# A change to a kernel

A Trainium2 kernel in raw Bass. Each change is traced through the code before it is run; then its result is given, and at the end why.

## The inputs

From the reference program:

~~~python
kernel_name = 'mk_gnn_ffn_d1_gnn_r8_6a3e82'
~~~

The reference program's inputs, by name, type and shape:

~~~text
x: float32 [6250, 256]
src: int32 [200000]
dst: int32 [200000]
edge_attr_16: float32 [200000, 16]
edge_attr_4: float32 [200000, 4]
L0_gnn_W_n: float32 [256, 256]
L0_gnn_attn_l: float32 [8, 32, 4]
L0_gnn_attn_r: float32 [8, 32, 4]
L0_gnn_attn_m: float32 [8, 16, 4]
L0_ffn_router_w: float32 [8, 256]
L0_ffn_w1: float32 [8, 682, 256]
L0_ffn_w2: float32 [8, 256, 682]
L0_ffn_w3: float32 [8, 682, 256]
~~~

## The kernel

This version passes the check below. Parts that the changes do not touch are left out, as marked.

~~~python
import concourse.bass as bass
from concourse import mybir
from contextlib import ExitStack
F32 = mybir.dt.float32
I32 = mybir.dt.int32
BF16 = mybir.dt.bfloat16
ALU = mybir.AluOpType
ACT = mybir.ActivationFunctionType
AX = mybir.AxisListType
ds = bass.ds
P = 128
NODES, DIM = 6250, 256
# ... lines 13 to 15 left out
EXPERTS, HID = 8, 682
SLOPE, LN_EPS = 0.2, 1e-5
BLOCKS = -(-NODES // P)
LAST = NODES - (BLOCKS - 1) * P
ROWS = BLOCKS * P
EP, COLS = 125, 1600
# ... lines 22 to 24 left out
RC = 4 + T + F
# ... lines 26 to 29 left out
NI = 16
BT = NI * G
QUADS = NI // QI
BATCHES = -(-((EDGES + BLOCKS * (ITEM - 1)) // ITEM + 1) // NI)
ITEMS = BATCHES * NI
# ... lines 35 to 39 left out
KC = DIM // P
HCH = -(-HID // P)
HLAST = HID - (HCH - 1) * P
HALF = HID // 2
W13 = 2 * HID
TILES = (2 * NODES + EXPERTS * (P - 1)) // P
CAP = ROWS + P
SPARE = EXPERTS * (CAP + P)
# ... lines 48 to 53 stand in the diff
SUM_LAG = 20
ADD_LAG = 21
assert ROUNDS * 2 == BATCHES and EP * COLS == EDGES and PAD >= ITEM + 1 and NI * HEADS == P
BC = 7
GROUPS = BLOCKS // BC
EARLY = 5
assert BLOCKS % BC == 0 and TILES % BC == 0
class Steps:
    def __init__(self, eng, sem):
        self.eng, self.sem, self.base, self.n = eng, sem, 0, 0
# ... lines 64 to 70 left out
    def __call__(self, ins):
        ins.then_inc(self.sem, 1)
        self.n += 1
        if self.per is None:
            self.base += 1
            self.n = 0
            self.eng.wait_ge(self.sem, self.base)
        else:
            self.eng.wait_ge(self.sem, self.i * self.per + (self.start - self.first * self.per + self.n))
def wait_apart(eng, sem, value, tick):
    eng.wait_ge(sem, value)
# ... lines 82 to 93 left out
def node_view(dram):
    return dram.rearrange("(b p) d -> p b d", p=P)
def gnn_moe_kernel(nc, x, src, dst, edge16, edge4, w_n, attn_l, attn_r, attn_m, router_w, w1, w2, w3, out):
    def dram(name, shape, dt=F32):
        return nc.dram_tensor(name, shape, dt, kind="Internal").ap()
    table = dram("table", (ROWS, FD))
    rec_d = dram("rec_d", (EDGES + PAD, RC))
# ... lines 101 to 107 stand in the diff
    with ExitStack() as ctx:
        in_steps = []
        def sem(name, lasting=False):
            handle = nc.alloc_semaphore(name=name)
            if not lasting:
                in_steps.append(handle)
            return handle
# ... lines 115 to 118 left out
        def sb(stack, name, shape, dt=F32):
            return stack.enter_context(nc.sbuf_tensor(name, shape, dt))
        def ps(stack, name, shape):
            return stack.enter_context(nc.psum_tensor(name, shape, F32))
        dve_step, act_step, pool_step = (sem(n, lasting=True) for n in ("dve_step", "act_step", "pool_step"))
        dve_steps = Steps(nc.vector, dve_step)
        tick = sem("tick", lasting=True)
        ident = sb(ctx, "ident", [P, P])
# ... lines 127 to 134 stand in the diff
        work = acc[:, :, :, :].rearrange("p b h d -> p (b h d)")
        taken = [0]
        def take(n, count):
            at = [work[:, taken[0] + c * n:taken[0] + (c + 1) * n] for c in range(count)]
            taken[0] += n * count
            assert taken[0] <= (BLOCKS + 1) * PW
            return at
        edges_ctx = ctx.enter_context(ExitStack())
# ... lines 143 to 148 stand in the diff
        pen = sb(start_ctx, "pen", [P, COLS])
        junk = sb(start_ctx, "junk", [P, COLS])
        thr = sb(start_ctx, "thr", [P, BLOCKS])
        cnt = sb(start_ctx, "cnt", [P, BLOCKS + 1])
        cnt_ok = sem("cnt_ok")
        with ExitStack() as st:
            xall = sb(st, "xall", [P, BLOCKS, DIM])
            wall = sb(st, "wall", [P, KC, DIM + 2 * HT])
            wn_t = sb(st, "wn_t", [P, KC, DIM])
            bd = sb(st, "bd", [P, KC, 2, HT])
# ... lines 159 to 167 left out
            xt = sb(st, "xt", [P, 2, KC, P])
            xn = sb(st, "xn", [P, 2, DIM])
            fo = sb(st, "fo", [P, 2, FD])
            ps_w = ps(st, "ps_w", [P, 512])
            ps_t = [ps(st, f"ps_t{i}", [P, 512]) for i in range(2)]
            ps_f = [ps(st, f"ps_f{i}", [P, 512]) for i in range(2)]
            src_in, pen_ok, rec_zero, pad_zero, pad_ok, rec_ok = map(sem, ("src_in", "pen_ok", "rec_zero", "pad_zero", "pad_ok", "rec_ok"))
            chunk_in, rec_out = ([sem(f"{n}{u}") for u in range(2)] for n in ("chunk_in", "rec_out"))
            ident_zero, consts, x_in, w_in, dst_in, dst_none = map(
                sem, ("ident_zero", "consts", "x_in", "w_in", "dst_in", "dst_none"))
            pads, wt_ps, wt_sb, wlr_ps, wall_ok = map(sem, ("pads", "wt_ps", "wt_sb", "wlr_ps", "wall_ok"))
            stats_ok, var_ok, std_ok, xn_ok, xt_ps, xt_sb = map(sem, ("stats_ok", "var_ok", "std_ok", "xn_ok", "xt_ps", "xt_sb"))
            f_ps, f_sb = sem("f_ps"), sem("f_sb")
            f_out = [sem("f_out0"), sem("f_out1")]
            with nc.Block() as block:
                @block.gpsimd
                def _(pool):
# ... lines 185 to 194 left out
                    pool.memset(ident[:, :], 0.0).then_inc(ident_zero, 1)
# ... lines 196 to 201 left out
                    pool.affine_select(out=ident[:, :], in_=ident[:, :], compare_op=ALU.not_equal, fill=1.0,
# ... lines 203 to 205 left out
                def _(sp):
# ... lines 207 to 218 left out
                    def load_chunk(c, u):
                        for tile, edge in ((e16_st[u], edge16), (e4_st[u], edge4)):
                            f = edge.shape[1]
                            for part_of in SPREAD:
                                sp.dma_start(tile[part_of, :], edge.rearrange("(p t) f -> p (t f)", p=EP)[part_of, ds(c * (CHUNK * f), CHUNK * f)]).then_inc(chunk_in[u], 16)
                    def store_chunk(c, u):
                        sp.wait_ge(rec_ok, c + 1)
                        for part_of in SPREAD:
                            sp.dma_start(rec_d[0:EDGES, :].rearrange("(p t) c -> p (t c)", p=EP)[part_of, ds(c * (CHUNK * RC), CHUNK * RC)],
                                         rec_o[u][part_of, :]).then_inc(rec_out[u], 16)
                    def store_rows(b, u):
                        sp.wait_ge(f_sb, b + 1)
                        sp.dma_start(table[ds(b * P, P), :], fo[:, u, :]).then_inc(f_out[u], 16)
# ... lines 232 to 254 left out
                def _(act):
                    act.wait_ge(dve_step, 2)
                    for h in range(HEADS):
                        k, r = (h * HDIM) // P, (h * HDIM) % P
                        for s, a in enumerate((attn_l, attn_r)):
# ... lines 260 to 266 left out
                    act.copy(wn_t[:, 0, :], ps_w[:, 0:DIM])
                    act.copy(wn_t[:, 1, :], ps_w[:, DIM:2 * DIM]).then_inc(wt_sb, 1)
                    act.wait_ge(wlr_ps, 1)
                    for k in range(KC):
                        act.copy(wall[:, k, DIM:DIM + 2 * HT], ps_t[k][:, 0:2 * HT])
                    act.copy(rt[:, :, :], ps_f[0][:, 0:KC * EXPERTS].rearrange("p (k e) -> p k e", k=KC)).then_inc(wall_ok, 1)
                    act.wait_ge(var_ok, 1)
                    act.activation(rstd[:, :], mv[:, :, 1], ACT.Sqrt, bias=eps[:, 0:1]).then_inc(std_ok, 1)
                    def copy_xt(b, u):
                        act.wait_ge(xt_ps, b + 1)
                        act.copy(xt[:, u, :, :], ps_t[u][:, 0:KC * P].rearrange("p (k n) -> p k n", k=KC)).then_inc(xt_sb, 1)
# ... lines 278 to 280 left out
                    def pack(j, u):
# ... lines 282 to 285 left out
                        to = rec_o[u][0:EP, :].rearrange("p (t c) -> p t c", c=RC)
                        act.copy(to[:, :, 0], src_sb[0:EP, ds(c * CHUNK, CHUNK)])
                        act.copy(to[:, :, 1], dst_sb[0:EP, ds(c * CHUNK + 1, CHUNK)])
                        act.copy(to[:, :, 2], pen[0:EP, ds(c * CHUNK, CHUNK)])
                        act.copy(to[:, :, 4:4 + T], e4_st[u][0:EP, :].rearrange("p (t f) -> p t f", f=T))
                        act.copy(to[:, :, 4 + T:RC], e16_st[u][0:EP, :].rearrange("p (t f) -> p t f", f=F)).then_inc(rec_ok, 1)
# ... lines 292 to 311 left out
                def _(dve):
# ... lines 313 to 322 left out
                    def count(b):
                        dve.tensor_scalar(junk[:, :], dst_sb[:, 1:COLS + 1], thr[:, ds(b, 1)], 0.0, ALU.is_lt, ALU.add,
                                          accum_out=cnt[:, ds(b + 1, 1)]).then_inc(cnt_ok, 1)
# ... lines 326 to 329 left out
                    with dve.Fori(0, BLOCKS // BC) as c:
                        for j in range(BC):
                            dve.bn_stats(flat(stats[:, ds(c * BC + j, 1), :]), flat(xall[:, ds(c * BC + j, 1), :])).then_inc(stats_ok, 1)
# ... lines 333 to 336 left out
                    def norm(b, u):
                        dve.tensor_scalar(xn[:, u, :], flat(xall[:, ds(b, 1), :]), mv[:, ds(b, 1), 0],
                                          rstd[:, ds(b, 1)], ALU.subtract, ALU.mult).then_inc(xn_ok, 1)
                    def rows_out(b, u):
# ... lines 341 to 344 left out
                        dve.tensor_copy(er[:, ds(b, 1), :], ps_f[u][:, DIM + HT:DIM + 2 * HT].unsqueeze(1)).then_inc(f_sb, 1)
# ... lines 346 to 366 left out
                def _(pe):
                    pe.wait_ge(consts, 5)
                    pe.wait_ge(w_in, 16 * 26)
                    for k in range(KC):
                        for m in range(KC):
                            last = pe.transpose(ps_w[:, k * DIM + m * P:k * DIM + (m + 1) * P],
                                                wall[:, m, k * P:(k + 1) * P], ident[:, :])
                    last.then_inc(wt_ps, 1)
                    for k in range(KC):
                        pe.transpose(ps_f[0][:, k * EXPERTS:(k + 1) * EXPERTS], rt_rows[:, k * P:(k + 1) * P],
                                     ident[0:EXPERTS, 0:EXPERTS])
                    pe.wait_ge(wt_sb, 1)
                    for m in range(KC):
                        for k in range(KC):
                            last = pe.matmul(ps_t[m][:, 0:2 * HT], wn_t[:, k, m * P:(m + 1) * P],
                                             bd[:, k, :, :].rearrange("p s h -> p (s h)"), start=(k == 0), stop=(k == KC - 1))
                    last.then_inc(wlr_ps, 1)
                    pe.wait_ge(wall_ok, 1)
                    def turn(b, u):
                        pe.wait_ge(xn_ok, b + 1)
                        for k in range(KC):
                            last = pe.transpose(ps_t[u][:, k * P:(k + 1) * P],
                                                xn[:, u, k * P:(k + 1) * P], ident[:, :])
                        last.then_inc(xt_ps, 1)
                    def project(u):
                        for k in range(KC):
                            last = pe.matmul(ps_f[u][:, 0:DIM + 2 * HT], xt[:, u, k, :], wall[:, k, :],
                                             start=(k == 0), stop=(k == KC - 1))
                        last.then_inc(f_ps, 1)
                    turn(0, 0)
                    turn(1, 1)
                    for u in range(2):
                        pe.wait_ge(xt_sb, u + 1)
                        turn(2 + u, u)
                        project(u)
                    with pe.Fori(2, BLOCKS - 3, 2) as b:
                        for u in range(2):
                            pe.wait_ge(xt_sb, b + (u + 1))
                            turn(b + (2 + u), u)
                            pe.wait_ge(f_sb, b + (u - 1))
                            project(u)
                    for b in range(BLOCKS - 3, BLOCKS):
                        pe.wait_ge(xt_sb, b + 1)
                        if b + 2 < BLOCKS:
                            turn(b + 2, b % 2)
                        pe.wait_ge(f_sb, b - 1)
                        project(b % 2)
        with ExitStack() as st:
            steps_k = sb(st, "steps_k", [P, ITEMS])
            tri = sb(st, "tri", [P, BLOCKS])
            w_iota = sb(st, "w_iota", [P, ITEMS])
            se = sb(st, "se", [BLOCKS, 2])
            nblk = sb(st, "nblk", [BLOCKS, 1])
            nit = sb(st, "nit", [BLOCKS, 1])
            cend = sb(st, "cend", [BLOCKS, 1])
# ... lines 422 to 430 stand in the diff
            blk_f = sb(st, "blk_f", [1, ITEMS])
            ps_wt = [ps(st, f"ps_wt{i}", [P, 1024]) for i in range(2)]
            b_const, se_ps, nit_ok, cend_ps, passed_ok, blk_ps, blk_ok, list_ps, blk_out, base_in = map(
                sem, ("b_const", "se_ps", "nit_ok", "cend_ps", "passed_ok", "blk_ps", "blk_ok", "list_ps", "blk_out", "base_in"))
# ... lines 435 to 453 stand in the diff
                    sp.dma_start(base[:, :], blk_d.partition_broadcast(P)).then_inc(base_in, 16)
                    with sp.Fori(0, EXPERTS // 2) as i:
# ... lines 456 to 466 stand in the diff
                @block.gpsimd
                def _(pool):
                    pool.memset(tri[:, :], 1.0).then_inc(pool_step, 1)
                    pool.wait_ge(pool_step, 1)
                    pool.affine_select(out=tri[:, :], in_=tri[:, :], compare_op=ALU.is_ge, fill=0.0, base=0,
                                       pattern=[[1, BLOCKS]], channel_multiplier=-1).then_inc(b_const, 1)
                    pool.iota(w_iota[:, :], pattern=[[1, ITEMS]], base=0, channel_multiplier=0,
                              allow_small_or_imprecise_dtypes=True).then_inc(b_const, 1)
                    for u in range(2):
                        pool.memset(w2o[u][:, HCH - 1, :], 0.0).then_inc(out_free[u], 1)
# ... lines 477 to 489 stand in the diff
                    dve.wait_ge(b_const, 2)
                    dve.wait_ge(se_ps, 1)
                    dve_steps(dve.tensor_copy(se[:, :], ps_c[0:BLOCKS, 0:2]))
                    dve_steps(dve.tensor_tensor(nblk[:, :], se[:, 1:2], se[:, 0:1], ALU.subtract))
# ... lines 494 to 501 left out
                    for g in range(2):
                        dve_steps(dve.tensor_scalar(blk_f[:, g * HI:(g + 1) * HI], ps_b[0:1, g * 512:g * 512 + HI], float(P), None, ALU.mult))
                        last = dve.tensor_copy(blk_i[:, g * HI:(g + 1) * HI], ps_b[0:1, g * 512:g * 512 + HI])
# ... lines 505 to 510 left out
                    dve_steps(dve.memset(start_i[:, ITEMS:ITEMS + NI], EDGES))
                    dve_steps(dve.tensor_scalar(start_i[:, 0:ITEMS], start_f[:, :], float(EDGES), None, ALU.min))
                @block.tensor
                def _(pe):
# ... lines 515 to 522 left out
                    last.then_inc(blk_ps, 1)
                    pe.wait_ge(blk_ok, 1)
                    for g in range(2):
                        last = pe.matmul(ps_b[0:1, g * 512:g * 512 + HI], dq[:, :], passed[:, g * HI:(g + 1) * HI], start=True, stop=True)
                    last.then_inc(list_ps, 1)
# ... lines 528 to 534 stand in the diff
                                for o, w, rows in outs:
                                    k = rows.shape[0]
                                    last = pe.transpose(tile[0:w, o:o + k], rows, ident[0:k, 0:k])
                                last.then_inc(turned, 1)
                @block.scalar
                def _(act):
                    act.sem_inc(turned_sb, 2)
                    with act.Fori(0, EXPERTS // 2) as i:
                        for u in range(2):
                            act.wait_ge(out_free[u], i + 1)
# ... lines 545 to 561 stand in the diff
            rows = [sb(st, f"rows{w}", [P, BT, FD]) for w in range(2)]
            idx = [sb(st, f"idx{w}", [P, BT], I32) for w in range(2)]
            rec = [sb(st, f"rec{w}", [P, BT, RC]) for w in range(2)]
            prep_f = [sb(st, f"prep_f{w}", [P, P]) for w in range(2)]
            rel_b = sb(st, "rel_b", [BT, P], BF16)
# ... lines 567 to 597 left out
            ps_e16 = ps(st, "ps_e16", [P, 512])
            ps_p = ps(st, "ps_p", [P, 512])
            ps_term = [ps(st, f"ps_term{u}", [P, 512]) for u in range(2)]
            ps_acc = [ps(st, f"ps_acc{u}", [P, 512]) for u in range(2)]
            ps_x = ps(st, "ps_x", [P, 512])
            ps_l = ps(st, "ps_l", [P, 512])
# ... lines 604 to 616 left out
            (prep_ok, stored, prep_ps, rows_ok, idx_ok, taken_ok, rel_ok, first_ok, far_ok, item_made, e16_ps, e16_sb, term_ps, term_used, scored, xs_ps,
             ends_ok, ends_ps, linked, carry_ps, tops_ok, back_ps, less_max, p_ok, exp_ok, less_ok, scale_ok, rescaled, msg_ok, square_ok, hot_ok,
             acc_done, added, e3_const) = map(sem, (
# ... lines 620 to 622 left out
            pen_ok = sem("pen_turned")
            rec_in, dst_row_in, pen_in = ([sem(f"{n}{w}") for w in range(2)] for n in ("rec_in", "dst_row_in", "pen_in"))
            gathered = [sem(f"gathered{q}") for q in range(2 * QUADS)]
# ... lines 626 to 643 left out
            def is_item(i, at):
                return not isinstance(i, int) or 0 <= i * (2 * NI) + at < ITEMS
# ... lines 646 to 659 left out
            with nc.Block() as block:
                @block.sync
                def _(sp):
                    def load_records(batch, w):
                        for u in range(NI):
                            k0 = sp.value_load(start_i[0:1, ds(batch * NI + u, 1)], min_val=0, max_val=EDGES)
                            sp.dma_start(of_item(rec[w], u).rearrange("p j c -> p (j c)"),
                                         rec_d[ds(k0, ITEM), :].rearrange("(p j) c -> p (j c)", j=G)).then_inc(rec_in[w], 16)
# ... lines 668 to 708 left out
                def _(pe):
                    def turn_e16(i, at, s, r):
# ... lines 711 to 713 left out
                        pe.transpose(ps_e16[:, 0:P], e16[s // QUADS][:, s % QUADS * QT:(s % QUADS + 1) * QT, :].rearrange("p t f -> p (t f)"),
                                     ident[:, :]).then_inc(e16_ps, 1)
# ... lines 716 to 721 left out
                    def right_terms(i, at, s, u):
                        b = pe.value_load(blk_i[0:1, ds(i * (2 * NI) + (at * QI + u), 1)], min_val=0, max_val=BLOCKS)
                        for j in range(G):
                            t = u * G + j
                            last = pe.matmul(ps_term[s % 2][:, t * HT:(t + 1) * HT], hot_t[s % 2][:, t, :], flat(er[:, ds(b, 1), :]),
# ... lines 727 to 740 left out
                    def turn_scores(i, w):
                        after(pe, less_max, batches(i, w, 1))
                        wait_apart(pe, scored, batches(i, w, 1, 1), tick)
                        for j in range(G):
                            last = pe.transpose(in_tile(x_at, j), score[:, j, :, :].rearrange("p i h -> p (i h)"), ident[:, :])
# ... lines 746 to 756 left out
                    def back(i, w):
                        wait_apart(pe, tops_ok, batches(i, w, 1, 1), tick)
                        for j in range(G):
                            last = pe.transpose(back_at[:, j * P:(j + 1) * P], in_tile(top_t[:, :], j), ident[:, :])
                        last.then_inc(back_ps, 1)
                    def turn_prep(i, w):
                        after(pe, less_ok, batches(i, w, 1))
                        wait_apart(pe, prep_ok, batches(i, w, 1, 3), tick)
                        pe.transpose(prep_at, prep_f[w][:, :], ident[:, :]).then_inc(prep_ps, 1)
# ... lines 766 to 785 left out
                def _(act):
                    def copy_e16(i, at, s):
# ... lines 788 to 790 left out
                        act.copy(e16_t[s % 2][:, :], ps_e16[:, 0:P]).then_inc(e16_sb, 1)
# ... lines 792 to 823 left out
                    def turn_penalties(i, w):
                        act.wait_ge(pen_in[w], i * 16 + 16)
                        after(act, tops_ok, batches(i, w, 1))
                        act.copy(pen_t[:, 0:ITEM].rearrange("q (p j) -> q p j", j=G),
                                 pen_in_rows[:, :].rearrange("q (j p) -> q p j", j=G)).then_inc(pen_ok, 1)
                    def unpack(i, w):
# ... lines 830 to 832 left out
                        act.copy(mask[w][:, :, :], rec[w][:, :, RC - F - T:RC - F])
                        act.copy(e16[w][:, :, :], rec[w][:, :, RC - F:RC]).then_inc(taken_ok, 1)
# ... lines 835 to 860 left out
                def _(dve):
# ... lines 862 to 866 left out
                    heads_of = ident[:, :].rearrange("p (i h) -> p h i", h=HEADS)
                    items_of = ident[:, :].rearrange("p (i h) -> p i h", h=HEADS)
# ... lines 869 to 871 left out
                    step(dve.tensor_copy(head_sel_t[:, :, :], ident[:, 0:HEADS].unsqueeze(1).to_broadcast([P, NI, HEADS])))
# ... lines 873 to 878 left out
                    def prepare(i, w):
                        dve.wait_ge(rec_in[w], i * (16 * NI) + 32 * NI)
                        after(dve, prep_ps, batches(i, w, 1, 1))
                        of_items = base[:, ds(batches(i, w, NI, 2 * NI), NI)]
# ... lines 883 to 926 left out
                    def link(i, w):
# ... lines 928 to 934 left out
                        dve.tensor_scalar(drop_d[:, :], ident[:, 0:HEADS], drop[:, :], None, ALU.mult).then_inc(linked, 1)
# ... lines 936 to 956 left out
                    def add(i, at, m):
                        k1 = i * (2 * NI) + (at + 1)
                        b = dve.value_load(blk_i[0:1, ds(i * (2 * NI) + at, 1)], min_val=0, max_val=BLOCKS)
                        so_far = acc[:, ds(b, 1), :, :].rearrange("p a h d -> p (a h) d")
# ... lines 961 to 1000 left out
                    all_slots(slot, dve, step)
        edges_ctx.close()
        clear_sems()
        w13 = sb(ctx, "w13", [P, EXPERTS, KC * W13])
# ... lines 1005 to 1011 stand in the diff
            row = [sb(st, f"row{r}", [P, BC, RW]) for r in range(RING)]
            inv = sb(st, "inv", [P, BLOCKS, HEADS])
            stats = sb(st, "stats2", [P, BC, 6])
            mv = sb(st, "mv2", [P, BC, 2])
# ... lines 1016 to 1018 left out
            xt = [sb(st, f"xt2{u}", [P, KC, P]) for u in range(2)]
# ... lines 1020 to 1031 left out
            slots = sb(st, "slots", [P, 2, BLOCKS], I32)
            upper = sb(st, "upper", [P, P])
            pad = sb(st, "pad", [P, RW])
            pad_row = sb(st, "pad_row", [1, EXPERTS], I32)
            count = sb(st, "count", [P, EXPERTS])
            tiles_i = sb(st, "tiles_i", [P, EXPERTS], I32)
            tiles = sb(st, "tiles", [P, EXPERTS])
            tend = sb(st, "tend", [P, EXPERTS])
            skip = sb(st, "skip", [1, EXPERTS])
            tau = sb(st, "tau", [P, TILES])
            past = sb(st, "past", [P, TILES, EXPERTS])
            texp = sb(st, "texp", [P, TILES])
            row_f = sb(st, "row_f", [1, TILES])
# ... lines 1045 to 1050 stand in the diff
                 "slot_ps", "slot_used", "row_ok", "tally_ok", "count_ps", "pad_ok2", "pads_out", "dummy_out"))
# ... lines 1052 to 1057 stand in the diff
                @block.gpsimd
                def _(pool):
                    pool.iota(rank[:, :], pattern=[[-1, EXPERTS]], base=EXPERTS, channel_multiplier=0,
                              allow_small_or_imprecise_dtypes=True).then_inc(r_const, 1)
# ... lines 1062 to 1074 left out
                    for b in range(BLOCKS):
                        g, j = divmod(b, BC)
                        pool.wait_ge(row_ok, g + 1)
                        for k in range(2):
                            pool.indirect_dma_start(slots_x, bass.IndirectOffsetOnAxis(ap=slots[:, k, b:b + 1], axis=0),
                                                    row[g % RING][:, j, :], None).then_inc(sent[g % RING], 16)
                    for r in range(RING):
                        pool.wait_ge(sent[r], 32 * BC * len(range(r, GROUPS, RING)))
                @block.sync
                def _(sp):
                    def load(g):
                        lo, hi = g * BC, (g + 1) * BC
                        if g == GROUPS - 1:
                            sp.wait_ge(x_zero, 1)
                            sp.dma_start(xg[g % RING][0:LAST, BC - 1, :], x[(BLOCKS - 1) * P:NODES, :]).then_inc(x_in[g % RING], 16)
                            hi -= 1
# ... lines 1091 to 1098 stand in the diff
                                 pad[:, :].unsqueeze(1).to_broadcast([P, EXPERTS, RW])).then_inc(dummy_out, 16)
                    for g in range(GROUPS):
                        sp.wait_ge(x2_ok, g + 1)
                        sp.dma_start(x2_dram[g * BC * P:(g + 1) * BC * P, :].rearrange("(b p) d -> p b d", p=P), xg[g % RING][:, :, :]).then_inc(x2_out[g % RING], 16)
                        if g + RING < GROUPS:
# ... lines 1104 to 1109 stand in the diff
                        sp.dma_start(slots_x[ds(r, P), :], pad[:, :]).then_inc(pads_out, 16)
                    sp.wait_ge(pads_out, 16 * EXPERTS)
# ... lines 1112 to 1118 stand in the diff
                        act.wait_ge(var_ok, g + 1)
                        act.activation(rstd[:, :], mv[:, :, 1], ACT.Sqrt, bias=eps[:, 0:1]).then_inc(std_ok, 1)
                    def copies(g):
                        for b in range(g * BC, (g + 1) * BC):
                            act.wait_ge(xt_ps, b + 1)
                            if b >= 2:
                                act.wait_ge(l_ps, b - 1)
                            act.copy(xt[b % 2][:, :, :], ps_t[b % 2][:, 0:KC * P].rearrange("p (k n) -> p k n", k=KC)).then_inc(xt_sb, 1)
# ... lines 1127 to 1138 stand in the diff
                    def turn(b):
                        pe.wait_ge(xn_ok, b + 1)
                        if b >= 2:
                            pe.wait_ge(xt_sb, b - 1)
                        for k in range(KC):
                            last = pe.transpose(ps_t[b % 2][:, k * P:(k + 1) * P], row[b // BC % RING][:, b % BC, k * P:(k + 1) * P], ident[:, :])
                        last.then_inc(xt_ps, 1)
                    def logits(b):
                        g, j = divmod(b, BC)
                        pe.wait_ge(xt_sb, b + 1)
                        if g >= 2 and j == 0:
                            pe.wait_ge(less_ok, g - 1)
                        for k in range(KC):
                            last = pe.matmul(ps_l[g % 2][:, j * EXPERTS:(j + 1) * EXPERTS], xt[b % 2][:, k, :], rt[:, k, :], start=(k == 0), stop=(k == KC - 1))
                        last.then_inc(l_ps, 1)
                    def places(g):
                        pe.wait_ge(pick_ok, g + 1)
                        if g:
                            pe.wait_ge(slot_used, g)
                            pe.wait_ge(tally_ok, g)
                        at = ps_s[:, 0:BC * EXPERTS].rearrange("p (b e) -> p b e", e=EXPERTS)
                        pe.matmul(at, upper[:, :], hit[:, :, :], start=True, stop=False)
# ... lines 1161 to 1173 stand in the diff
                    pe.matmul(ps_s[:, 0:EXPERTS], ones[:, :], tally[:, :], start=True, stop=True).then_inc(count_ps, 1)
                @block.vector
                def _(dve):
                    step = dve_steps
# ... lines 1178 to 1181 left out
                    def normal(g):
                        r, cb = g % RING, slice(g * BC, (g + 1) * BC)
                        rows4 = acc[:, cb, :, 0:HDIM]
                        step(dve.tensor_tensor(rows4, rows4, inv[:, cb, :].unsqueeze(3).to_broadcast([P, BC, HEADS, HDIM]), ALU.mult))
                        x4 = xg[r][:, :, :].rearrange("p b (h d) -> p b h d", h=HEADS)
# ... lines 1187 to 1189 left out
                        for j in range(BC):
                            dve.bn_stats(stats[:, j, :], xg[r][:, j, :]).then_inc(stats_ok, 1)
# ... lines 1192 to 1195 left out
                        if g >= RING:
                            dve.wait_ge(sent[r], 32 * BC * (g // RING))
                        for j in range(BC):
                            dve.tensor_scalar(row[r][:, j, 0:DIM], xg[r][:, j, :], mv[:, j, 0:1], rstd[:, j:j + 1], ALU.subtract, ALU.mult).then_inc(xn_ok, 1)
# ... lines 1200 to 1205 left out
                    def route(g):
                        r, cb, last = g % RING, slice(g * BC, (g + 1) * BC), g == GROUPS - 1
                        logits = ps_l[g % 2][:, 0:BC * EXPERTS].rearrange("p (b e) -> p b e", e=EXPERTS)
                        dve.wait_ge(l_ps, BC * (g + 1))
                        step(dve.tensor_reduce(den[:, :], logits, AX.X, ALU.max))
                        dve.tensor_tensor(prob[:, :, :], logits, over(den[:, :]), ALU.subtract).then_inc(less_ok, 1)
# ... lines 1212 to 1247 left out
                        if last:
                            step(dve.tensor_tensor(slots_f[:, :, :], slots_f[:, :, :], real[:, :].unsqueeze(1).to_broadcast([P, 2, BC]), ALU.mult))
                            step(dve.tensor_tensor(slots_f[:, :, :], slots_f[:, :, :], spare[:, :, :], ALU.add))
                        dve.tensor_copy(slots[:, :, cb], slots_f[:, :, :]).then_inc(row_ok, 1)
                    dve.wait_ge(r_const, 7)
                    normal(0)
                    for g in range(1, GROUPS):
                        if g == GROUPS - 1:
                            dve.wait_ge(xn_ok, BC * (g - RING + 1))
                            dve.wait_ge(x2_out[g % RING], 16 * (g // RING))
                            dve.memset(xg[g % RING][:, BC - 1, :], 0.0).then_inc(x_zero, 1)
                        normal(g)
                        route(g - 1)
                    route(GROUPS - 1)
                    dve.wait_ge(count_ps, 1)
                    step(dve.tensor_copy(count[:, :], ps_s[:, 0:EXPERTS]))
                    dve.tensor_tensor(pad_row[:, :], count[0:1, :], first_row[0:1, :], ALU.add).then_inc(pad_ok, 1)
                    step(dve.tensor_scalar(tiles_i[:, :], count[:, :], float(P - 1), None, ALU.add))
# ... lines 1266 to 1278 left out
        UT = 3
        assert TILES % UT == 0
        taken[0] = 0
        xs, xt, hs, ht, yo = take(RW, UT), take(KC * P, UT), take(HID, UT), take(HCH * P, UT), take(DIM, UT)
        HCUT = HCH // 2
        with ExitStack() as st:
            w2s = sb(st, "w2s", [P, EXPERTS, HCH * DIM])
            gate = [sb(st, f"gate{v}", [P, 1]) for v in range(UT)]
            to = [sb(st, f"to{v}", [P, 1], I32) for v in range(UT)]
            w2s_in = sem("w2s_in")
            ps_h = [ps(st, f"ps_h{n}", [P, 512]) for n in range(4)]
            ps_g = ps(st, "ps_g", [P, 1024])
            ps_t = ps(st, "ps_t3", [P, 512])
            ps_y = ps(st, "ps_y3", [P, 512])
            xs_in = [sem(f"xs_in{v}") for v in range(UT)]
            y_out = [sem(f"y_out{v}") for v in range(UT)]
            xt_ps, xt_sb, h1_ps, h3_ps, silu_ok, h_ok, ht_ps, ht_a, ht_d, y_ps, y_sb, gate_eq, to_ok, o_out = map(sem, (
# ... lines 1296 to 1310 left out
            with nc.Block() as block:
                @block.sync
                def _(sp):
                    for k in range(TILES):
# ... lines 1315 to 1318 left out
                        sp.dma_start(xs[k % UT], slots_x[ds(r, P), :]).then_inc(xs_in[k % UT], 16)
# ... lines 1320 to 1328 left out
                def _(pool):
                    for k in range(TILES):
# ... lines 1331 to 1333 left out
                        pool.indirect_dma_start(x2_dram, bass.IndirectOffsetOnAxis(ap=to[k % UT][:, 0:1], axis=0), yo[k % UT], None,
                                                compute_op=ALU.add).then_inc(y_out[k % UT], 16)
                @block.scalar
                def _(act):
                    def copy_xt(i, v):
                        act.wait_ge(xt_ps, i * UT + (v + 1))
                        act.copy(xt[v], ps_t[:, 0:KC * P]).then_inc(xt_sb, 1)
                    def finish(i, v):
# ... lines 1342 to 1344 left out
                        act.copy(ht[v][:, 0:HCUT * P], ps_g[:, 0:HCUT * P]).then_inc(ht_a, 1)
# ... lines 1346 to 1365 left out
                def _(dve):
                    def targets(i, v):
# ... lines 1368 to 1370 left out
                        dve.scalar_tensor_tensor(gate[v][:, :], xs[v][:, DIM:DIM + 1], tile_rank[:, ds(k, 1)], xs[v][:, DIM + 1:DIM + 2],
                                                 ALU.is_equal, ALU.mult).then_inc(gate_eq, 1)
                        dve.tensor_copy(to[v][:, :], xs[v][:, DIM + 3:RW])
                        dve.wait_ge(gate_eq, k + 1)
                        dve.tensor_tensor(gate[v][:, :], gate[v][:, :], xs[v][:, DIM + 2:DIM + 3], ALU.add).then_inc(to_ok, 1)
                    def finish(i, v):
                        i, v = (i, v - 1) if v else (i - 1, UT - 1)
                        dve.wait_ge(ht_ps, i * UT + (v + 1))
                        n = HCH - 1 - HCUT
                        dve.tensor_copy(ht[v][:, HCUT * P:(HCH - 1) * P], ps_g[:, 512:512 + n * P])
                        dve.tensor_copy(ht[v][0:HLAST, (HCH - 1) * P:HCH * P],
                                        ps_g[0:HLAST, 512 + n * P:512 + (n + 1) * P]).then_inc(ht_d, 1)
# ... lines 1383 to 1396 left out
                def _(pe):
                    def turn(i, v):
                        pe.wait_ge(xs_in[v], i * 16 + 16)
                        for k in range(KC):
                            last = pe.transpose(ps_t[:, k * P:(k + 1) * P], xs[v][:, k * P:(k + 1) * P], ident[:, :])
                        last.then_inc(xt_ps, 1)
                    def up(e, v, m, done):
                        for half in range(2):
                            for k in range(KC):
                                at = k * W13 + m * HID + half * HALF
                                last = pe.matmul(ps_h[2 * m + half][:, 0:HALF], xt[v][:, k * P:(k + 1) * P],
                                                 flat(w13[:, ds(e, 1), at:at + HALF]), start=(k == 0), stop=(k == KC - 1))
                        last.then_inc(done, 1)
                    def turn_h(v):
                        for c in range(HCH):
                            w = min(P, HID - c * P)
                            last = pe.transpose(ps_g[0:w, ht_at(c):ht_at(c) + P], hs[v][:, c * P:c * P + w], ident[:, :])
                        last.then_inc(ht_ps, 1)
                    def down(e, v):
                        for c in range(HCH):
                            w = min(P, HID - c * P)
                            last = pe.matmul(ps_y[:, 0:DIM], ht[v][0:w, c * P:(c + 1) * P],
                                             flat(w2s[0:w, ds(e, 1), c * DIM:(c + 1) * DIM]), start=(c == 0), stop=(c == HCH - 1))
                        last.then_inc(y_ps, 1)
                    def expert(k):
                        return pe.value_load(tile_expert[0:1, ds(k, 1)], min_val=0, max_val=EXPERTS - 1)
                    def tile(i, v):
# ... lines 1424 to 1436 left out
                        if not last_tile:
                            turn(*((i, v + 1) if v + 1 < UT else (i + 1, 0)))
# ... lines 1439 to 1447 left out
                    turn(0, 0)
# ... lines 1449 to 1476 left out
~~~

## The check

Each version is built for the chip and then run in the instruction-level simulator with its race detector on. The run must end, and the outputs must be finite and agree with the reference within bounds. A version can fail by a data race, a semaphore race, a deadlock, NaN or inf, wrong values, a read of memory that it has not written, or a refusal by the build. The simulator fills memory that was never written with NaN and refuses most reads of bytes that still belong to an earlier tile.

## Change 1, to the kernel above

~~~diff
--- before.py
+++ after.py
@@ -48,6 +48,7 @@
 SLOTS = SPARE + 2 * P
 RW = DIM + 4
 RING = 3
+W_RING = 2
 ROUNDS = BATCHES // 2
 PER_ROUND = 2 * (2 * QUADS + 10)
 LAG = 18
@@ -101,7 +102,6 @@
     blk_d = dram("blk_d", (ITEMS,))
     rel_d = [dram(f"rel_d{w}", (NI * ITEM,), BF16) for w in range(2)]
     pen_d = [dram(f"pen_d{w}", (NI, ITEM)) for w in range(2)]
-    w13_t = dram("w13_t", (EXPERTS, P, KC, W13))
     w2_t = dram("w2_t", (EXPERTS, P, HCH, DIM))
     x2_dram = dram("x2_dram", (ROWS + P, DIM))
     slots_x = dram("slots_x", (SLOTS, RW))
@@ -127,8 +127,6 @@
         ones = sb(ctx, "ones", [P, P])
         iota_row = sb(ctx, "iota_row", [P, P])
         part = sb(ctx, "part", [P, 1])
-        blk_i = sb(ctx, "blk_i", [1, ITEMS], I32)
-        start_i = sb(ctx, "start_i", [1, ITEMS + NI], I32)
         rt = sb(ctx, "rt", [P, KC, EXPERTS])
         zero_row = sb(ctx, "zero_row", [P, DIM])
         acc = sb(ctx, "acc", [P, BLOCKS + 1, HEADS, HDIM + 1])
@@ -143,6 +141,8 @@
         er = sb(edges_ctx, "er", [P, BLOCKS + 1, HT])
         bm = sb(edges_ctx, "bm", [P, 8, HT])
         base = sb(edges_ctx, "base", [P, ITEMS])
+        blk_i = sb(edges_ctx, "blk_i", [1, ITEMS], I32)
+        start_i = sb(edges_ctx, "start_i", [1, ITEMS + NI], I32)
         start_ctx = ctx.enter_context(ExitStack())
         dst_sb = sb(start_ctx, "dst_sb", [P, COLS + 1], I32)
         src_sb = sb(start_ctx, "src_sb", [P, COLS], I32)
@@ -422,9 +422,7 @@
             dq = sb(st, "dq", [BLOCKS, 1])
             passed = sb(st, "passed", [BLOCKS, ITEMS])
             start_f = sb(st, "start_f", [1, ITEMS])
-            wrow = [[sb(st, f"wrow{m}{i}", [P, HCH, DIM]) for i in range(2)] for m in range(2)]
             w2row = [sb(st, f"w2row{i}", [P, KC, HID]) for i in range(2)]
-            w13o = [sb(st, f"w13o{i}", [P, KC, W13]) for i in range(2)]
             w2o = [sb(st, f"w2o{i}", [P, HCH, DIM]) for i in range(2)]
             ps_c = ps(st, "ps_c", [P, 512])
             ps_b = ps(st, "ps_b", [P, 1024])
@@ -435,19 +433,15 @@
             wrow_in = [sem("wrow_in0"), sem("wrow_in1")]
             w_out = [sem("w_out0"), sem("w_out1")]
             turned, turned_sb, out_free = sem("turned"), sem("turned_sb"), [sem("out_free0"), sem("out_free1")]
-            TURNS = 2 * KC + HCH // 2
+            TURNS = HCH // 2
             HI = ITEMS // 2
             def weight_turns(u):
-                for m in range(2):
-                    for k in range(KC):
-                        yield [(c * P, P, wrow[m][u][0:(P if c < HCH - 1 else HLAST), c, k * P:(k + 1) * P]) for c in range(HCH)]
                 for c2 in range(HCH // 2):
                     yield [((c % 2) * 512 + k * P, P if c < HCH - 1 else HLAST,
                             w2row[u][:, k, c * P:min((c + 1) * P, HID)]) for c in (2 * c2, 2 * c2 + 1) for k in range(KC)]
             with nc.Block() as block:
                 @block.sync
                 def _(sp):
-                    full = (HCH - 1) * P
                     sp.wait_ge(blk_ok, 1)
                     sp.dma_start(blk_d.unsqueeze(0), blk_f[:, :]).then_inc(blk_out, 16)
                     sp.wait_ge(blk_out, 16)
@@ -456,11 +450,6 @@
                         for u in range(2):
                             sp.wait_ge(turned, i * (2 * TURNS) + (u + 1) * TURNS)
                             e = i * 2 + u
-                            for m, w in enumerate((w1, w3)):
-                                sp.dma_start(wrow[m][u][:, 0:HCH - 1, :],
-                                             w[ds(e, 1), 0:full, :].rearrange("a (c p) d -> p (a c) d", p=P)).then_inc(wrow_in[u], 16)
-                                sp.dma_start(wrow[m][u][0:HLAST, HCH - 1, :],
-                                             w[ds(e, 1), full:HID, :].rearrange("a p d -> (a p) d")).then_inc(wrow_in[u], 16)
                             sp.dma_start(w2row[u][:, :, :],
                                          w2[ds(e, 1), :, :].rearrange("a (k p) h -> p (a k) h", p=P)).then_inc(wrow_in[u], 16)
                     sp.wait_ge(base_in, 16)
@@ -477,13 +466,9 @@
                     with pool.Fori(0, EXPERTS // 2) as i:
                         for u in range(2):
                             e = i * 2 + u
-                            for m in range(2):
-                                pool.wait_ge(turned_sb, i * (2 * TURNS) + (u * TURNS + (m + 1) * KC + 2))
-                                pool.dma_start(w13_t[ds(e, 1), :, :, m * HID:(m + 1) * HID].rearrange("a p k n -> (a p) k n"),
-                                               w13o[u][:, :, m * HID:(m + 1) * HID]).then_inc(w_out[u], 16)
                             pool.wait_ge(turned_sb, i * (2 * TURNS) + ((u + 1) * TURNS + 2))
                             pool.dma_start(w2_t[ds(e, 1), :, :, :].rearrange("a p k n -> (a p) k n"), w2o[u][:, :, :]).then_inc(w_out[u], 16)
-                            pool.wait_ge(w_out[u], i * 48 + 48)
+                            pool.wait_ge(w_out[u], i * 16 + 16)
                             pool.sem_inc(out_free[u], 1)
                 @block.vector
                 def _(dve):
@@ -528,7 +513,7 @@
                     pe.sem_inc(turned, 2 * TURNS)
                     with pe.Fori(0, EXPERTS // 2) as i:
                         for u in range(2):
-                            pe.wait_ge(wrow_in[u], i * 80 + 80)
+                            pe.wait_ge(wrow_in[u], i * 16 + 16)
                             for n, outs in enumerate(weight_turns(u)):
                                 pe.wait_ge(turned_sb, i * (2 * TURNS) + (u * TURNS + n + 1))
                                 tile = ps_wt[(u * TURNS + n) % 2]
@@ -545,17 +530,13 @@
                             for n in range(TURNS):
                                 act.wait_ge(turned, i * (2 * TURNS) + (2 * TURNS + u * TURNS + n + 1))
                                 tile = ps_wt[(u * TURNS + n) % 2]
-                                if n < 2 * KC:
-                                    m, k = divmod(n, KC)
-                                    last = act.copy(w13o[u][:, k, m * HID:(m + 1) * HID], tile[:, 0:HID])
+                                c = 2 * n
+                                if c + 1 < HCH - 1:
+                                    last = act.copy(w2o[u][:, c:c + 2, :],
+                                                    tile[:, :].rearrange("p (c d) -> p c d", c=2)[:, :, 0:DIM])
                                 else:
-                                    c = 2 * (n - 2 * KC)
-                                    if c + 1 < HCH - 1:
-                                        last = act.copy(w2o[u][:, c:c + 2, :],
-                                                        tile[:, :].rearrange("p (c d) -> p c d", c=2)[:, :, 0:DIM])
-                                    else:
-                                        act.copy(w2o[u][:, c, :], tile[:, 0:DIM])
-                                        last = act.copy(w2o[u][0:HLAST, c + 1, :], tile[0:HLAST, 512:512 + DIM])
+                                    act.copy(w2o[u][:, c, :], tile[:, 0:DIM])
+                                    last = act.copy(w2o[u][0:HLAST, c + 1, :], tile[0:HLAST, 512:512 + DIM])
                                 last.then_inc(turned_sb, 1)
         start_ctx.close()
         with ExitStack() as st:
@@ -1005,7 +986,6 @@
         tile_expert = sb(ctx, "tile_expert", [1, TILES], I32)
         tile_row = sb(ctx, "tile_row", [1, TILES], I32)
         tile_rank = sb(ctx, "tile_rank", [P, TILES])
-        weights_in = sem("weights_in")
         with ExitStack() as st:
             wide = [P, BC, EXPERTS]
             xg = [sb(st, f"xg{r}", [P, BC, DIM]) for r in range(RING)]
@@ -1045,6 +1025,10 @@
             ps_t = [ps(st, f"ps_t2{i}", [P, 512]) for i in range(2)]
             ps_l = [ps(st, f"ps_l{i}", [P, 512]) for i in range(2)]
             ps_s = ps(st, "ps_s", [P, 512])
+            ps_w13 = ps(st, "ps_w13", [P, 1024])
+            wrow = [sb(st, f"wrow{i}", [P, HCH, DIM]) for i in range(W_RING)]
+            wrow_in = [sem(f"wrow_in2{i}") for i in range(W_RING)]
+            w_ps, w_sb = sem("w_ps"), sem("w_sb")
             (r_const, x_zero, x2_ok, stats_ok, var_ok, std_ok, xn_ok, xt_ps, xt_sb, l_ps, less_ok, exp_done, pick_ok, slot_ps, slot_used, row_ok, tally_ok,
              count_ps, pad_ok, pads_out, dummy_out) = map(sem, (
                  "r_const", "x_zero", "x2_ok", "stats2_ok", "var2_ok", "std2_ok", "xn2_ok", "xt2_ps", "xt2_sb", "l_ps", "less_top", "exp_done", "pick_ok",
@@ -1052,6 +1036,8 @@
             x_in, x2_out, sent = ([sem(f"{n}{r}") for r in range(RING)] for n in ("xg_in", "x2_out", "sent"))
             def over(ap):
                 return ap.unsqueeze(2).to_broadcast(wide)
+            def of_group(g):
+                return range(2 * EXPERTS * g // GROUPS, 2 * EXPERTS * (g + 1) // GROUPS)
             def arrived(g):
                 return 16 * (g // RING + 1) + (16 if g == GROUPS - 1 else 0)
             with nc.Block() as block:
@@ -1091,8 +1077,12 @@
                         sp.dma_start(xg[g % RING][:, 0:hi - lo, :], x[lo * P:hi * P, :].rearrange("(b p) d -> p b d", p=P)).then_inc(x_in[g % RING], 16)
                     for g in range(RING):
                         load(g)
-                    for e in range(EXPERTS):
-                        sp.dma_start(w13[:, e, :], w13_t[e].rearrange("p k n -> p (k n)")).then_inc(weights_in, 16)
+                    def load_weights(n):
+                        w, full, to = (w1, w3)[n % 2], (HCH - 1) * P, wrow[n % W_RING]
+                        sp.dma_start(to[:, 0:HCH - 1, :], w[n // 2, 0:full, :].rearrange("(c p) d -> p c d", p=P)).then_inc(wrow_in[n % W_RING], 16)
+                        sp.dma_start(to[0:HLAST, HCH - 1, :], w[n // 2, full:HID, :]).then_inc(wrow_in[n % W_RING], 16)
+                    for n in range(W_RING):
+                        load_weights(n)
                     sp.dma_start(x2_dram[ROWS:ROWS + P, :], zero_row[:, :]).then_inc(dummy_out, 16)
                     sp.wait_ge(r_const, 7)
                     sp.dma_start(slots_x[EXPERTS * CAP:EXPERTS * CAP + EXPERTS * P, :].rearrange("(a p) d -> p a d", p=P),
@@ -1104,6 +1094,10 @@
                             sp.wait_ge(xn_ok, (g + 1) * BC)
                             sp.wait_ge(x2_out[g % RING], 16 * (g // RING + 1))
                             load(g + RING)
+                        for n in of_group(g):
+                            if n + W_RING < 2 * EXPERTS:
+                                sp.wait_ge(w_ps, KC * (n + 1))
+                                load_weights(n + W_RING)
                     sp.wait_ge(pad_ok, 1)
                     for e in range(EXPERTS):
                         r = sp.value_load(pad_row[0:1, e:e + 1], min_val=0, max_val=EXPERTS * CAP - P)
@@ -1112,7 +1106,6 @@
                     sp.wait_ge(dummy_out, 32)
                     for r in range(RING):
                         sp.wait_ge(x2_out[r], 16 * len(range(r, GROUPS, RING)))
-                    sp.wait_ge(weights_in, 16 * EXPERTS)
                 @block.scalar
                 def _(act):
                     def root(g):
@@ -1127,12 +1120,21 @@
                     def exps(g):
                         act.wait_ge(less_ok, g + 1)
                         act.activation(prob[:, :, :], prob[:, :, :], ACT.Exp).then_inc(exp_done, 1)
+                    def keep_weights(n):
+                        for k in range(KC):
+                            act.wait_ge(w_ps, KC * n + k + 1)
+                            at = k * W13 + n % 2 * HID
+                            act.copy(w13[:, n // 2, at:at + HID], ps_w13[:, 0:HID]).then_inc(w_sb, 1)
                     root(0)
                     copies(0)
+                    for n in of_group(0):
+                        keep_weights(n)
                     for g in range(1, GROUPS):
                         root(g)
                         exps(g - 1)
                         copies(g)
+                        for n in of_group(g):
+                            keep_weights(n)
                     exps(GROUPS - 1)
                 @block.tensor
                 def _(pe):
@@ -1161,13 +1163,27 @@
                         for j in range(BC - 1):
                             pe.matmul(at[:, j + 1:BC, :], ones[:, :], hit[:, j:j + 1, :].to_broadcast([P, BC - 1 - j, EXPERTS]), start=False, stop=False)
                         pe.matmul(at, ones[:, :], tally[:, :].unsqueeze(1).to_broadcast(wide), start=False, stop=True).then_inc(slot_ps, 1)
+                    def turn_weights(n):
+                        pe.wait_ge(wrow_in[n % W_RING], 32 * (n // W_RING + 1))
+                        for k in range(KC):
+                            if n or k:
+                                pe.wait_ge(w_sb, KC * n + k)
+                            for c in range(HCH):
+                                w = P if c < HCH - 1 else HLAST
+                                last = pe.transpose(ps_w13[:, c * P:c * P + w], wrow[n % W_RING][0:w, c, k * P:(k + 1) * P], ident[0:w, 0:w])
+                            last.then_inc(w_ps, 1)
                     turn(0)
-                    for b in range(1, BLOCKS):
-                        turn(b)
+                    for b in range(1, BLOCKS + 1):
+                        if b % BC:
+                            turn(b)
                         logits(b - 1)
                         if b % BC == BC - 1 and b > BC:
                             places(b // BC - 1)
-                    logits(BLOCKS - 1)
+                        if b % BC == 0:
+                            for n in of_group(b // BC - 1):
+                                turn_weights(n)
+                            if b < BLOCKS:
+                                turn(b)
                     places(GROUPS - 1)
                     pe.wait_ge(tally_ok, GROUPS)
                     pe.wait_ge(slot_used, GROUPS)
~~~

### Trace

1. The diff, hunk by hunk.
- `W_RING = 2` is new, and DRAM tensor `w13_t` is gone.
- `blk_i` and `start_i` move from `ctx` to `edges_ctx`.
- In the second stage, `wrow` and `w13o` go, `TURNS` becomes `HCH // 2`, and the constants 80 and 48 become 16 and 16. The w1/w3 loads, turns, copies and stores go.
- In the routing stage, `weights_in` goes. New are `ps_w13`, `wrow[0..1]`, `wrow_in`, `w_ps`, `w_sb` and `of_group`.
- SP gains `load_weights`, ACT `keep_weights`, PE `turn_weights`. PE's `turn(b)` at multiples of BC moves behind the weights.

2. Constants. NODES = 6250 gives BLOCKS = 49. BC = 7 gives GROUPS = 7. RING = 3, EXPERTS = 8, KC = 2, HCH = 6, HLAST = 682 - 640 = 42.
`of_group(g)` is range(16g//7, 16(g+1)//7): g0 {0,1}, g1 {2,3}, g2 {4,5}, g3 {6,7,8}, g4 {9,10}, g5 {11,12}, g6 {13,14,15}. All 16 matrices are covered once, but two groups hold three while the ring holds two.

3. Second stage, counts with TURNS = 3. PE opens with `pe.sem_inc(turned, 2 * TURNS)`, so 6.
- SP waits for `turned` 3 and 6 at i=0, both already met. At i=1, u=0 it waits for 9, which is 6 plus the three turns of expert 0, so `w2row[0]` is free.
- Each load adds 16 to `wrow_in[u]`, and PE waits i*16+16. The last trip, i=3, waits for 64.
- ACT's first wait is 7, met by the first turn. PE's waits on `turned_sb` run 1, 2, 3 with 2 given in advance, so a tile is reused only after the copy two turns earlier.
- Tile parity (u*3+n)%2 gives 0,1,0,1,0,1 and starts at 0 again next trip.

4. Pool there: one store per expert, hence `i * 16 + 16`, after `turned_sb` reaches i*6+(u+1)*3+2. Then `out_free` rises, and ACT waits for i+1 against the initial memset. ACT's `c = 2 * n` gives 0, 2, 4; the last takes the HLAST branch. This stage agrees with itself.

5. Is `blk_i` or `start_i` used after `edges_ctx.close()`? The printed uses are in the second stage, `load_records`, `right_terms` and `add`, all before the close. The printed lines after the close use `pad_row` and `tile_expert`. Nothing printed reads the old names later.

6. Transposes of the new stage. Input `wrow[...][0:w, c, k*P:(k+1)*P]` is [w,128], the identity is [w,w], and the output is [128,w] at column c*128. Column 512 starts the second bank at c=4, so no output crosses a bank. For c=5, rows 0:42 are read, which is what the second DMA writes. The unwritten rows 42 to 127 of that chunk are never read.
ACT copies 682 columns into `w13[:, n // 2, at:at + HID]` with at = k*W13 + (n%2)*HID. The reader `up` uses k*W13 + m*HID + half*HALF, so the layout matches.

7. PSUM: `ps_t` 2, `ps_l` 2, `ps_s` 1 and `ps_w13` 2 banks make 7 of 8. Does PE write `ps_w13` while ACT reads it? PE waits `w_sb` >= KC*n+k before each turn but the first, and ACT waits `w_ps` >= KC*n+k+1. They alternate strictly, so no bank collision is possible.

8. Slot reuse of `wrow`: SP waits `w_ps` >= 2(n+1) before loading n+2, which is after both turns of n. PE waits 32*(n//2+1), the full count of both DMAs. The increments of successive loads on one semaphore cannot mix, because the next load follows PE's pass of the previous count.

9. SBUF. `w13` is 87,296 bytes, `acc` 50*8*33*4 = 52,800, `xg` 21,504, `row` 21,840, `wrow` 2*6*256*4 = 12,288, `past` 3,360. These and the small printed tiles come to roughly 210,000 bytes of about 212,992 usable, the Trainium skill's 208 KiB per partition. Several tiles of the routing stage are left out, so the total cannot be formed; a refusal stays possible but is not shown.

10. Order of engines around group 0. PE at b=7 does `logits(6)`, turns weights 0 and 1, then `turn(7)`. ACT does `copies(0)`, `keep_weights(0)`, `keep_weights(1)`, `root(1)`. Weights 0 and 1 are loaded before SP's loop, so neither engine needs DVE's group 1 first. `turn(7)` needs `xn_ok` 8, which needs `root(1)`, which ACT now reaches. Group 0 advances.

11. Groups 1 and 2. SP at g=0 waits `w_ps` 2 and 4 and loads 2 and 3; at g=1 it loads 4 and 5; at g=2 it loads 6 and 7. Each is issued one group ahead of its turn. Before these, SP performs `load(3)`, `load(4)`, `load(5)`, which depend on `xn_ok` and `x2_out` of earlier groups. These advance.

12. Group 3 is where three matrices meet a ring of two. PE at b=28 runs `turn_weights` for 6, 7, 8. Matrix 8 is loaded only by SP's `load_weights(n + W_RING)` with n=6, inside g=3. What stands before it on SP? At g=3, g + RING = 6 < 7, so `load(g + RING)` is `load(6)`, and 6 == GROUPS - 1 makes it execute `sp.wait_ge(x_zero, 1)`.

13. Who raises `x_zero`? Only DVE's `dve.memset(xg[g % RING][:, BC - 1, :], 0.0).then_inc(x_zero, 1)` at g=6, after `normal(5)` and `route(4)`. `route(4)` waits `l_ps` >= 35, so it needs PE's `logits(34)`, at b=35. PE gets there only after the weights at b=28.
PE turns 6 and 7, then `pe.wait_ge(wrow_in[0], 32 * 5)` for n=8. Loads 0, 2, 4, 6 have given 128; 160 needs load 8. SP holds load 8 behind `x_zero`.

14. Can another path free it? ACT is inside `keep_weights(8)`, waiting `w_ps` >= 17, before `root(4)`, so DVE's `normal(4)` also lacks its `std_ok`. No printed line raises `x_zero` or `wrow_in[0]` elsewhere. The cycle is SP to DVE to PE to SP, on every schedule.

15. Remaining place: group 6 also has three matrices, but SP at g=4 to 6 makes no further `load`, so of these two groups only group 3 closes the cycle.

16. Weighing: the counts, layouts and bank alternation hold, and the SBUF total is tight without being shown to overflow. The cycle at group 3 does not depend on timing. The forecast is that the run stops with PE waiting for matrix 8, SP for `x_zero` and DVE behind ACT.

Verdict before the run: it deadlocks (chance of passing: 4 in 100).

### Result

The version deadlocked.

~~~text
DeadlockException: Deadlock detected!
simulate(): machine quiescent with 12 timeline(s) still parked — deadlock:
  Core 0: DVE waits for ACT, ACT waits for PE, PE waits for SP, SP waits for DVE.
  The program has branches, so an instruction said to be still to come may never run.
  Core 0: DVE is stuck at I-11729 (Reciprocal, kernel.py:1211): std2_ok (Sem113) is 4 and must be >= 5. ACT I-10623 (Activation, kernel.py:1113) would add 1, but comes 3 instructions after I-10619, where ACT is stuck; 2 more instructions would add to it.
  Core 0: ACT is stuck at I-10619 (TensorCopy, kernel.py:1127): w_ps (Sem106) is 16 and must be >= 17. PE I-11082 (Matmult, kernel.py:1173) would add 1, but comes 6 instructions after I-11076, where PE is stuck; 15 more instructions would add to it.
  Core 0: PE is stuck at I-11076 (EventSemaphore, just before ker
~~~

## Trying a fix

Steps 12 to 14 found this cycle: the message's ACT, with `w_ps` at 16 of 17, awaits matrix 8's first turn, and DVE, with `std2_ok` at 4 of 5, awaits `root(4)`. The message is cut at PE. A repair must issue group g's refills before `load(g + RING)`.

~~~diff
--- before.py
+++ after.py
@@ -1091,12 +1091,12 @@
                         sp.wait_ge(x2_ok, g + 1)
                         sp.dma_start(x2_dram[g * BC * P:(g + 1) * BC * P, :].rearrange("(b p) d -> p b d", p=P), xg[g % RING][:, :, :]).then_inc(x2_out[g % RING], 16)
+                        for n in of_group(g):
+                            if n + W_RING < 2 * EXPERTS:
+                                sp.wait_ge(w_ps, KC * (n + 1))
+                                load_weights(n + W_RING)
                         if g + RING < GROUPS:
                             sp.wait_ge(xn_ok, (g + 1) * BC)
                             sp.wait_ge(x2_out[g % RING], 16 * (g // RING + 1))
                             load(g + RING)
-                        for n in of_group(g):
-                            if n + W_RING < 2 * EXPERTS:
-                                sp.wait_ge(w_ps, KC * (n + 1))
-                                load_weights(n + W_RING)
                     sp.wait_ge(pad_ok, 1)
                     for e in range(EXPERTS):
~~~

SP now issues loads 8, 9 and 10 before the `x_zero` wait. `route(4)` likely needs `places(4)` at b=41; that needs matrices 9 and 10, already issued, while 11 is turned only at b=42. Delaying `load(g + RING)` until group g's turns is safe, since groups g+1 and g+2 are already loaded. Counts and space stay unchanged. The remaining risk is a later fault, in the last stage or the values, that the deadlock hid. Chance of passing: 88 in 100.

The patched version passed the check.

The run confirms that the cycle is gone; the patched version was not run on a chip. The patch cures the fault and keeps the whole change. For g = 0 to 3, `load(g + RING)` now stands behind the turns of group g, though only g = 3 needed the new order.

"A repair must issue" is too strong: by the code, raising `x_zero` ahead of `normal(4)` would also cut the cycle. `route(4)` needing `places(4)` guesses at left-out lines.

## Why change 1 failed

An instruction that stands behind a stuck wait on its engine does not run; the message shows this rule in its instructions that come after a stuck one. Its printed part has PE waiting for SP and SP for DVE, but names neither semaphore; that they are `wrow_in[0]` and `x_zero` follows from the code. Before the change, no load of `w13` stood behind `x_zero`: SP issued the copies of `w13_t` to `w13` before the group loop. A chip would hang too (not run); the Trainium skill's page on debugging hangs lists unsatisfiable semaphore waits as a cause.

The trace in hindsight. The forecast of a deadlock was right, and steps 12 to 14 decided it. Step 14's "The cycle is SP to DVE to PE to SP" leaves ACT out, although the step names ACT's wait just before: the message has DVE waiting for ACT and ACT for PE. DVE stops in `normal(4)` and does not reach the `route(4)` wait of step 13, though that dependence exists too. Step 9 could not close the SBUF total because tiles are left out; the run, and the pass of the patched version, settle that the build accepts it.

To carry over. When loads join an in-order queue that already carries a late wait, check for each load whether it stands behind a wait whose producer needs that load first, directly or through other engines. A group with more loads than ring slots is one place to look, since its extra loads are issued only while the group is being worked on.
